# A change to a kernel

A Trainium2 kernel in raw Bass. Each change is traced through the code before it is run; then its result is given, and at the end why.

## The inputs

From the reference program:

~~~python
kernel_name = 'mk_perceiver_d1_seqx_r4_40e0aa'
~~~

The reference program's inputs, by name, type and shape:

~~~text
x: float32 [64, 32, 512]
ctx_512: float32 [64, 257, 128]
L0_xattn_Wq: float32 [2048, 512]
L0_xattn_w_kc_q: float32 [16, 128, 384]
L0_xattn_w_kc_kv: float32 [16, 128, 128]
L0_xattn_W_qr: float32 [16, 384, 64]
L0_xattn_W_kr: float32 [16, 128, 64]
L0_xattn_Wo: float32 [512, 2048]
L0_attn_basis_q: float32 [64, 512]
L0_attn_phase_q: float32 [512, 64]
L0_attn_amp_q: float32 [512, 64]
L0_attn_basis_k: float32 [64, 512]
L0_attn_phase_k: float32 [512, 64]
L0_attn_amp_k: float32 [512, 64]
L0_attn_basis_v: float32 [64, 512]
L0_attn_phase_v: float32 [512, 64]
L0_attn_amp_v: float32 [512, 64]
L0_attn_basis_o: float32 [64, 512]
L0_attn_phase_o: float32 [512, 64]
L0_attn_amp_o: float32 [512, 64]
L0_ffn_amp_w: float32 [512, 512]
L0_ffn_amp_b: float32 [512]
L0_ffn_ph_w: float32 [512, 512]
L0_ffn_ph_b: float32 [512]
L0_ffn_ent_w: float32 [2, 512, 2048]
L0_ffn_ent_b: float32 [2, 2048]
L0_ffn_ent_pw: float32 [2, 2048, 512]
L0_ffn_ent_pb: float32 [2, 512]
L0_ffn_path_w: float32 [2, 2, 512, 512]
L0_ffn_path_b: float32 [2, 2, 512]
L0_ffn_phase: float32 [2, 2, 512]
L0_ffn_ln3_g: float32 [2, 512]
L0_ffn_ln3_b: float32 [2, 512]
L0_ffn_ln4_g: float32 [2, 512]
L0_ffn_ln4_b: float32 [2, 512]
~~~

## The kernel

This version passes the check below. Parts that the changes do not touch are left out, as marked.

~~~python
from contextlib import ExitStack
import numpy as np
import concourse.bass as bass
from concourse import mybir
ALU = mybir.AluOpType
ACT = mybir.ActivationFunctionType
F32 = mybir.dt.float32
F32R = mybir.dt.float32r
AX_X = mybir.AxisListType.X
P = 128
B, S, D = 64, 32, 512
L, DC = 257, 128
# ... lines 13 to 16 left out
TILES = B * S // P
BT = P // S
# ... lines 19 to 24 left out
def wait(engine, sem, value):
    if isinstance(value, int) and value <= 0:
        return
    engine.wait_ge(sem, value)
# ... lines 29 to 41 left out
def low_part(nc, low, value, high):
    return nc.vector.tensor_tensor(low, value, high.bitcast(F32), ALU.subtract)
def query_path(nc, x_s, early, w_qr, w_kr, late, angle_q, centre_q, x1, spare, crossing, ident, eps, w_vo_dram, q_dram):
    with ExitStack() as ctx:
        sb = lambda n, s, dtype=F32: ctx.enter_context(nc.sbuf_tensor(n, s, dtype))
        pair = lambda n, s: [sb(f"{n}_{part}", s, F32R) for part in ("high", "low")]
        used = []
        def sem(name):
            handle = ctx.enter_context(nc.semaphore(name))
# ... lines 51 to 74 left out
        staged = x1[:, 8:16].rearrange("p t d -> p (t d)").rearrange("p (b h s) -> p b h s", b=B, h=2)
        qr_sb = spare[:, 2 * ROWS:2 * ROWS + 2 * B * G].rearrange("p (n b s) -> p n b s", n=2, b=B)
        w_vo = pair("b_w_vo", [P, 2, D])
        ps = ctx.enter_context(nc.psum_tensor("b_ps", [P, 8, D], F32))
        A_BANK, P_BANK, Q_BANK, QR_BANK, QC_BANK, VO_BANK = 0, 2, 3, 4, 5, 7
        x_loaded = [[sem(f"b_x_loaded{w}{u}") for u in range(4)] for w in range(2)]
        x_tallied, x_measured, x_rooted, x_inverted, x_offset, x_normed, x_turned, x_rounded, x_split = (
            sem(f"b_x_{n}") for n in ("tallied", "measured", "rooted", "inverted", "offset", "normed", "turned", "rounded", "split"))
# ... lines 83 to 92 left out
        block = ctx.enter_context(nc.Block())
# ... lines 94 to 196 left out
        def _(pool):
            pool.wait_ge(centre_loaded, 16)
            def turn_keys(i, e):
# ... lines 200 to 203 left out
                for n in range(2):
                    key = raw_early[:, ab, D + n * DQ:D + (n + 1) * DQ].rearrange("p (c k) -> p c k", c=CQ)
                    nc.gpsimd.tensor_tensor(turn_part[:, n], key, centre[:, 2 * v + n].unsqueeze(2).to_broadcast(shape),
                                            ALU.mult).then_inc(key_multiplied, 1)
# ... lines 208 to 215 left out
            crossing.rotate_first(nc, pool, spare[:, 2 * ROWS + 2 * B * G:2 * ROWS + 2 * B * G + 2 * L].rearrange("p (n l) -> p n l", n=2))
        @block.vector
        def _(dve):
# ... lines 219 to 225 left out
            def invert_group(g):
# ... lines 227 to 229 left out
                nc.vector.scalar_tensor_tensor(offset[:], moments[:, :, 0], -1.0, rstd[:], ALU.mult, ALU.mult).then_inc(x_offset, 1)
            def split_x(t):
                dve.wait_ge(x_rounded, t + 1)
                low_part(nc, x_place(x_t[1], t), flipped(t), x_place(x_t[0], t)).then_inc(x_split, 1)
            def split_keys(i, e):
                dve.wait_ge(key_rounded, 4 * i + e + 1)
                low_part(nc, key_parts[1][:, e], turned_raw[:, e % 2], key_parts[0][:, e]).then_inc(key_split, 1)
            def split_wq(i, ab):
                dve.wait_ge(wq_rounded, 2 * i + ab + 1)
                low_part(nc, wq_parts[1][:, ab], raw_early[:, ab, 0:D].rearrange("p (c k) -> p c k", c=CD), wq_parts[0][:, ab]).then_inc(wq_split, 1)
            def rotate(i, J, k):
# ... lines 241 to 247 left out
                nc.vector.tensor_tensor(rot[:, k % 2], weight, angles, ALU.mult).then_inc(rot_ready, 1)
            def split_rot(n, k):
                dve.wait_ge(rot_rounded, n + 1)
                wait(dve, multiplied, n - 1)
                low_part(nc, rot_parts[1][:, k % 2], rot[:, k % 2], rot_parts[0][:, k % 2]).then_inc(rot_split, 1)
# ... lines 253 to 258 left out
            def split_vo(i, J):
                dve.wait_ge(vo_rounded, 2 * i + J + 1)
                low_part(nc, w_vo[1][:, J], ps[:, VO_BANK], w_vo[0][:, J]).then_inc(vo_split, 1)
            def unit(i, J, final=False):
                U = 2 * i + J
                begins, ends = first(i) and J == 0, final and J == 1
                for k in range(4):
# ... lines 266 to 297 left out
                    if not (ends and k >= 2):
                        rotate(i + (k >= 2 and J == 1), J if k < 2 else 1 - J, (k + 2) % 4)
                    if not (ends and k == 3):
# ... lines 301 to 320 left out
        def _(pe):
            def turn_x(t):
                pe.wait_ge(x_normed, t + 1)
                wait(pe, x_split, t - 3 if t < 10 else t - 1)
                for c in range(CD):
                    last = nc.tensor.transpose(flipped(t)[:, c], xin[:, t // 4 % 2, t % 4, c * P:(c + 1) * P], ident[:])
# ... lines 327 to 353 left out
            def reduce(U, sign):
# ... lines 355 to 357 left out
                for s in range(G):
                    at = s if sign else G - 1 - s
                    for ab in range(2):
                        one = nc.tensor.matmul(ps[ab * R:(ab + 1) * R, QR_BANK, s * B:(s + 1) * B], m_sb[:, ab, sign, at * R:(at + 1) * R],
                                               q_sb[:, ab, sign, s * B:(s + 1) * B], start=True, stop=True)
# ... lines 363 to 419 left out
        def _(act):
# ... lines 421 to 427 left out
            def round_x(t):
                act.wait_ge(x_turned, t + 1)
                nc.scalar.activation(x_place(x_t[0], t), flipped(t), ACT.Copy).then_inc(x_rounded, 1)
            def round_keys(i, e):
                act.wait_ge(key_ready, 4 * i + e + 1)
                wait(act, multiplied, 8 * i + e - 3)
                nc.scalar.activation(key_parts[0][:, e], turned_raw[:, e % 2], ACT.Copy).then_inc(key_rounded, 1)
            def round_wq(i, ab):
                act.wait_ge(early_loaded[ab], 16 * (i + 1))
                wait(act, projected, 8 * i - 1 + ab)
                nc.scalar.activation(wq_parts[0][:, ab], raw_early[:, ab, 0:D].rearrange("p (c k) -> p c k", c=CD), ACT.Copy).then_inc(wq_rounded, 1)
            def round_rot(n, k):
                act.wait_ge(rot_ready, n + 1)
                wait(act, multiplied, n - 1)
                nc.scalar.activation(rot_parts[0][:, k % 2], rot[:, k % 2], ACT.Copy).then_inc(rot_rounded, 1)
            def copy_p(U, ab):
                act.wait_ge(multiplied, 4 * U + 2 * ab + 1)
                wait(act, m_stored, 4 * (U - 1) + 2 * ab + 2)
                nc.scalar.activation(p_sb[:, ab], ps[:, P_BANK], ACT.Copy).then_inc(p_copied, 1)
            def store_a(U, ab, sign):
                act.wait_ge(projected, 4 * U + 2 * sign + ab + 1)
                wait(act, reduced, 4 * (U - 1) + 2 * sign + 2)
                nc.scalar.activation(q_sb[:, ab, sign], ps[:, A_BANK + ab], ACT.Copy).then_inc(a_stored, 1)
            def store_qr(U, sign):
                act.wait_ge(reduced, 4 * U + 2 * sign + 2)
                wait(act, carried, 4 * (U - 1) + 2 * sign + 2)
                nc.scalar.activation(qr_sb[:, sign].rearrange("p b s -> p s b"), ps[:, QR_BANK].rearrange("p (s b) -> p s b", s=G),
                                     ACT.Copy).then_inc(qr_stored, 1)
            def store_qc(U, J, sign):
                base = BASES[J][sign]
                for ab in range(2):
                    act.wait_ge(carried, 4 * U + 2 * sign + ab + 1)
                    nc.scalar.activation(staged[:, :, ab, base:base + G], ps[:, QC_BANK + ab].rearrange("p (b s) -> p b s", b=B),
                                         ACT.Copy).then_inc(qc_stored, 1)
            def store_vo(i, J):
                act.wait_ge(vo_done, 2 * i + J + 1)
                wait(act, w_vo_out[J], 32 * i)
                nc.scalar.activation(w_vo[0][:, J], ps[:, VO_BANK], ACT.Copy).then_inc(vo_rounded, 1)
# ... lines 466 to 471 left out
            def unit(i, J, final=False):
                U = 2 * i + J
                begins, ends = first(i) and J == 0, final and J == 1
# ... lines 475 to 517 left out
                if not ends:
# ... lines 519 to 559 left out
class Crossing:
    def __init__(self, nc, ctx, cache_t, rope_kv):
        sb = lambda n, s: ctx.enter_context(nc.sbuf_tensor(n, s, F32))
        sem = lambda n: ctx.enter_context(nc.semaphore(n))
# ... lines 564 to 568 left out
        self.q = ctx.enter_context(nc.sbuf_tensor("c_q_first", [P, 2, H * S], F32R))
# ... lines 570 to 575 left out
        self.shared = [ctx.enter_context(nc.sbuf_tensor(f"c_shared_{part}", [P, H * D], F32R)) for part in ("high", "low")]
# ... lines 577 to 582 left out
        half = DC // 2
# ... lines 584 to 596 left out
    def rotate_first(self, nc, pool, part):
        pool.wait_ge(self.table_loaded, 16)
        pool.wait_ge(self.raw_loaded[0], 48)
        nc.gpsimd.tensor_tensor(part[:, 0], self.raw[0], self.table[:, 0], ALU.mult).then_inc(self.pool_chained, 1)
        nc.gpsimd.tensor_tensor(part[:, 1], self.swapped[0], self.table[:, 1], ALU.mult).then_inc(self.pool_chained, 1)
# ... lines 602 to 609 left out
def cross_attention(nc, crossing, holo, x, q_dram, w_vo_dram, ends_dram, x1, spare, stat, ident, eps, half_pi, left_counted):
    with ExitStack() as ctx:
        sb = lambda n, s, dtype=F32: ctx.enter_context(nc.sbuf_tensor(n, s, dtype))
        pair = lambda n, s: [sb(f"{n}_{part}", s, F32R) for part in ("high", "low")]
        sem = lambda n: ctx.enter_context(nc.semaphore(n))
        CH = H // HG
        STEPS = 2 * BT
        PAIRS = 2 * B
        END = L - 1
# ... lines 619 to 624 left out
        kv_t = [a[:, 0:L] for a in kv_even]
        kv = pair("c_kv", [P, BT, 2, P])
        q_later = sb("c_q", [P, BT - 2, H * S], F32R)
        q = [crossing.q[:, u] for u in range(2)] + [q_later[:, u] for u in range(BT - 2)]
        q_high = sb("c_q_high", [P, 2, H * S], F32R)
        keys = pair("c_key", [P, 2, LE])
        peak = sb("c_peak", [P, 2, 2])
        total = sb("c_total", [P, 2, 2])
        inverse = sb("c_inverse", [P, 2, 2])
        e = sb("c_e", [P, 2, 2, L])
        e_t = pair("c_e_t", [P, 2, 2, H * S])
        ends = sb("c_ends", [P, 2, CH])
        ends_spread = sb("c_ends_spread", [P, 2, P * CH])
        whole = sb("c_whole", [P, 2, H * S])
        mixed = pair("c_mixed", [P, 2, H, BT, S])
        w_vo, w_vo_loaded = crossing.w_vo, crossing.w_vo_loaded
        scratch = sb("c_scratch", [P, D])
        row_sum, neg_mean, squares = (sb(f"c_{n}", [P, 1]) for n in ("row_sum", "neg_mean", "squares"))
        sc_ps = ctx.enter_context(nc.psum_tensor("c_sc_ps", [P, 4, D], F32))
# ... lines 644 to 650 stand in the diff
        kv_turned, kv_rounded, kv_split = (sem(f"c_{n}") for n in ("kv_turned", "kv_rounded", "kv_split"))
        scored, peaked, exped, normed = sem("c_scored"), sem("c_peaked"), sem("c_exped"), sem("c_normed")
        turned, et_rounded, et_split, dve_chained = sem("c_turned"), sem("c_et_rounded"), sem("c_et_split"), sem("c_dve_chained")
        ended = sem("c_ended")
        ends_stored, ends_back = ([sem(f"c_{n}{v}") for v in range(2)] for n in ("ends_stored", "ends_back"))
        mix_done, mix_taken, mix_rounded, mix_split = (sem(f"c_{n}") for n in ("mix_done", "mix_taken", "mix_rounded", "mix_split"))
        warmed, rooted, inverted = sem("c_warmed"), sem("c_rooted"), sem("c_inverted")
        holo_loaded, holo_stepped, holo_cosined, holo_weighed = (sem(f"c_holo_{n}") for n in ("loaded", "stepped", "cosined", "weighed"))
        out_done, out_free, centred, squared, kept = (sem(f"c_{n}") for n in ("out_done", "out_free", "centred", "squared", "kept"))
        block = ctx.enter_context(nc.Block())
        q_in = q_dram.rearrange("b d h s -> b d (h s)")
        x_tiles = x.rearrange("(t p) d -> t p d", p=P)
        staged = x1[:, TILES // 2:].rearrange("p t d -> p (t d)").rearrange("p (b x) -> p b x", b=B)
        def queries_in(u, t):
            return 32 * (t + 1)
# ... lines 666 to 673 left out
        def known(i, least):
            return not isinstance(i, int) or i >= least
        @block.sync
        def _(sp):
            def spread_ends(i, u):
# ... lines 679 to 681 left out
                sp.wait_ge(ended, 2 * b + 2)
                sp.dma_start(ends_dram[at].rearrange("b p c -> p (b c)"), ends[:, v]).then_inc(ends_stored[v], 16)
                sp.wait_ge(ends_stored[v], 32 * i + 16 * (u // 2) + 16)
                sp.dma_start(ends_spread[:, v], ends_dram[at].rearrange("b p c -> b (p c)").to_broadcast([P, P * CH])).then_inc(ends_back[v], 16)
            def tile(i, w):
                for u in range(BT):
# ... lines 688 to 695 left out
                    if known(i, 1):
# ... lines 697 to 703 left out
            sp.wait_ge(rotated_, B)
            holo.load(sp, holo_loaded)
            for u in range(BT):
                spread_ends(TILES - 1, u)
            sp.wait_ge(x_loaded, 16 * TILES)
        @block.gpsimd
        def _(pool):
            pool.sem_clear(left_counted)
            pool.wait_ge(table_loaded, 16)
            def rotate(b, u, tile_of_b):
                pool.wait_ge(raw_loaded[u % 2], 48 * (2 * tile_of_b + u // 2 + 1))
                nc.gpsimd.tensor_tensor(part[:, 0], raw[u % 2], table[:, 0], ALU.mult).then_inc(pool_chained, 1)
                nc.gpsimd.tensor_tensor(part[:, 1], swapped[u % 2], table[:, 1], ALU.mult).then_inc(pool_chained, 1)
                pool.wait_ge(pool_chained, 2 * b + 2)
                wait(pool, scored, 2 * (b - BT) + 2)
                wait(pool, kv_turned, b - BT + 1)
# ... lines 720 to 731 stand in the diff
                                        mixed[0][:, w, :, u].bitcast(F32), ALU.subtract).then_inc(mix_split, 1)
            def split_queries(b, u):
                pool.wait_ge(q_rounded, b + 1)
                nc.gpsimd.tensor_tensor(q[u], q[u].bitcast(F32), q_high[:, u % 2].bitcast(F32), ALU.subtract).then_inc(q_split, 1)
            def split_keys(b, u):
                pool.wait_ge(key_rounded, b + 1)
                nc.gpsimd.tensor_tensor(keys[1][:, u % 2], kv_even[u], keys[0][:, u % 2].bitcast(F32), ALU.subtract).then_inc(key_split, 1)
            nc.gpsimd.memset(kv_later[:, :, L:], 0.0).then_inc(crossing.padded, 1)
            split_keys(0, 0)
            split_queries(0, 0)
            pool.wait_ge(crossing.padded, 2)
            rotate(1, 1, 0)
            split_keys(1, 1)
# ... lines 745 to 753 stand in the diff
                        rotate(b + 2, (u + 2) % BT, i + (u + 2) // BT)
                    if half == 1 and not (isinstance(b, int) and b + 2 >= B):
                        split_queries(b + 2, (u + 2) % BT)
                    if half == 1 and (u or known(i, 1)):
                        split_mixed(b - 1, (u - 1) % BT, w if u else 1 - w)
            in_tiles(pool, tile)
            split_mixed(B - 1, BT - 1, 1)
        @block.vector
        def _(dve):
            def find_peak(n, v):
                dve.wait_ge(scored, n + 1)
                wait(dve, exped, n - 1)
                nc.vector.tensor_reduce(peak[:, v], sc_ps[:, 2 * v:2 * v + 2, 0:L], AX_X, ALU.max, negate=True).then_inc(peaked, 1)
            def normalise(n, v):
                dve.wait_ge(exped, n + 1)
                wait(dve, ended, n - 1)
# ... lines 770 to 782 stand in the diff
                dve.wait_ge(ends_back[v], 32 * i + 16 * (u // 2) + 16)
                wait(dve, mix_split, b - 1)
                spread = ends_spread[:, v].rearrange("p (x c) -> p c x", c=CH)
                by_chunk = lambda a: a.rearrange("p (c x) -> p c x", c=CH)
                nc.vector.scalar_tensor_tensor(by_chunk(whole[:, v]), spread, kv_t[u][:, END:L], by_chunk(mix_ps[:]),
                                               ALU.mult, ALU.add).then_inc(mix_taken, 1)
            def add_out(t):
                dve.wait_ge(x_loaded, 16 * (t + 1))
                dve.wait_ge(out_done, t + 1)
                wait(dve, kept, t)
                row = x1[:, bass.ds(t, 1)].rearrange("p t d -> p (t d)")
                nc.vector.scalar_tensor_tensor(row, out_ps[:], 1.0, row, ALU.mult, ALU.add, accum_out=row_sum[:]).then_inc(out_free, 1)
                dve.wait_ge(out_free, t + 1)
                nc.vector.tensor_scalar(neg_mean[:], row_sum[:], -1.0 / D, None, ALU.mult).then_inc(centred, 1)
            def keep_moments(t):
                dve.wait_ge(squared, t + 1)
                nc.vector.tensor_copy(stat[:, 0, bass.ds(t, 1)], neg_mean[:])
                nc.vector.tensor_copy(stat[:, 1, bass.ds(t, 1)], squares[:]).then_inc(kept, 1)
            def tile(i, w):
                for j in range(STEPS):
                    n, u, half = STEPS * i + j, j // 2, j % 2
                    b = BT * i + u
# ... lines 805 to 817 stand in the diff
                        keep_moments(i - 2)
# ... lines 819 to 824 stand in the diff
            flat = lambda a: a.rearrange("p n l -> p (n l)")
            parts = [(phase[:, 0:D], flat(crossing.raw_pair)[:, 0:D]), (phase[:, D:2 * D], flat(crossing.swapped_pair)[:, 0:D]),
                     (phase[:, 2 * D:], flat(table[:])[:, 0:HOLO - 2 * D])]
            for angle, turns in parts:
                nc.vector.tensor_scalar(turns, angle, 1.0 / (2 * PI), MAGIC, ALU.mult, ALU.add).then_inc(holo_stepped, 1)
            dve.wait_ge(holo_stepped, 3)
            for angle, turns in parts:
                nc.vector.tensor_scalar(turns, turns, MAGIC, None, ALU.subtract).then_inc(holo_stepped, 1)
            for n, turn in enumerate((TURN_HI, TURN_LO)):
                dve.wait_ge(holo_stepped, 3 * n + 6)
                for angle, turns in parts:
                    nc.vector.scalar_tensor_tensor(angle, turns, -turn, angle, ALU.mult, ALU.add).then_inc(holo_stepped, 1)
            add_end(TILES - 1, BT - 1)
            dve.wait_ge(rooted, 1)
            nc.vector.reciprocal(stat[:, 1, 0:TILES - 2], stat[:, 1, 0:TILES - 2]).then_inc(inverted, 1)
# ... lines 840 to 842 left out
            nc.vector.tensor_tensor(holo.amp, holo.amp, holo.phase, ALU.mult).then_inc(holo_weighed, 1)
# ... lines 844 to 848 left out
        def _(act):
            def exponential(n, v):
                act.wait_ge(peaked, n + 1)
                wait(act, turned, n - 1)
                wait(act, ended, n - 1)
                for c in range(2):
                    last = nc.scalar.activation(e[:, v, c], sc_ps[:, 2 * v + c, 0:L], ACT.Exp, bias=peak[:, v, c:c + 1],
                                                accum_out=total[:, v, c:c + 1])
                last.then_inc(exped, 1)
            def round_turned(n, b, u, half):
                act.wait_ge(turned, n + 1)
                if half == 0:
                    wait(act, mix_done, b - 1)
                nc.scalar.activation(e_t[0][:, u % 2, :, 2 * P * half:2 * P * (half + 1)], et_ps[:].rearrange("p (k x) -> p k x", k=2),
                                     ACT.Copy).then_inc(et_rounded, 1)
# ... lines 864 to 870 stand in the diff
                nc.scalar.activation(q_high[:, u % 2], q[u].bitcast(F32), ACT.Copy).then_inc(q_rounded, 1)
            def round_keys(b, u):
                act.wait_ge(rotated_, b + 1)
                wait(act, scored, 2 * b - 2)
                nc.scalar.activation(keys[0][:, u % 2], kv_even[u], ACT.Copy).then_inc(key_rounded, 1)
            def round_mixed(b, u, t, w):
                act.wait_ge(mix_taken, b + 1)
                if u == 0:
                    wait(act, out_done, t - 1)
                nc.scalar.activation(mixed[0][:, w, :, u], whole[:, u % 2].rearrange("p (h s) -> p h s", h=H), ACT.Copy).then_inc(mix_rounded, 1)
            def square_row(t):
                act.wait_ge(centred, t + 1)
                row = x1[:, bass.ds(t, 1)].rearrange("p t d -> p (t d)")
                if isinstance(t, int) and t == 0:
                    act.wait_ge(warmed, 1)
                nc.scalar.activation(scratch[:], row, ACT.Square, bias=neg_mean[:], accum_out=squares[:]).then_inc(squared, 1)
            def tile(i, w):
                for j in range(STEPS):
                    n, u, half = STEPS * i + j, j // 2, j % 2
                    b = BT * i + u
                    if not (isinstance(n, int) and n == PAIRS - 1):
                        exponential(n + 1, 1 - half)
                    round_turned(n, b, u, half)
                    if half == 0:
                        round_kv(b, u)
                    if half == 1 and (u or known(i, 1)):
                        round_mixed(b - 1, (u - 1) % BT, i if u else i - 1, w if u else 1 - w)
                    if not (isinstance(b, int) and b + 2 >= B):
                        if half == 0:
                            round_queries(b + 2, (u + 2) % BT, i + (u + 2) // BT)
                        else:
                            round_keys(b + 2, (u + 2) % BT)
                    if j == 3 and known(i, 2):
                        square_row(i - 2)
            nc.scalar.activation(scratch[:, 0:1], ident[:, 0:1], ACT.Exp).then_inc(warmed, 1)
            round_keys(0, 0)
            round_queries(0, 0, 0)
            exponential(0, 0)
            round_keys(1, 1)
            round_queries(1, 1, 0)
            in_tiles(act, tile)
            round_mixed(B - 1, BT - 1, TILES - 1, 1)
            act.wait_ge(holo_stepped, 12)
            nc.scalar.activation(holo.phase, holo.phase, ACT.Abs).then_inc(holo_cosined, 1)
            act.wait_ge(holo_cosined, 1)
            nc.scalar.activation(holo.phase, holo.phase, ACT.Sin, bias=half_pi[:], scale=-1.0).then_inc(holo_cosined, 1)
            act.wait_ge(kept, TILES - 2)
            nc.scalar.activation(stat[:, 1, 0:TILES - 2], stat[:, 1, 0:TILES - 2], ACT.Sqrt, bias=eps[:], scale=1.0 / D).then_inc(rooted, 1)
            for t in (TILES - 2, TILES - 1):
                square_row(t)
        @block.tensor
        def _(pe):
            def score(n, b, t, u, half):
                if half == 0:
                    pe.wait_ge(q_split, b + 1)
                    pe.wait_ge(key_split, b + 1)
                wait(pe, exped, n - 1)
                for c in range(2):
                    at = slice((2 * half + c) * P, (2 * half + c + 1) * P)
                    last = multiply_parts(nc, sc_ps[:, 2 * half + c, 0:LE], [q_high[:, u % 2, at], q[u][:, at]], [a[:, u % 2] for a in keys], True, True)
                last.then_inc(scored, 1)
            def turn_weights(n, half):
                pe.wait_ge(normed, n + 1)
                wait(pe, et_split, n)
                for c in range(2):
                    for k in range(2):
                        last = nc.tensor.transpose(et_ps[:, (2 * k + c) * P:(2 * k + c + 1) * P], e[:, half, c, k * P:(k + 1) * P], ident[:])
# ... lines 938 to 946 stand in the diff
                pe.wait_ge(kv_split, b + 1)
                wait(pe, mix_taken, b)
                for k in range(2):
                    last = multiply_parts(nc, mix_ps[:], [a[:, u, k] for a in kv], [a[:, u % 2, k] for a in e_t], k == 0, k == 1)
                last.then_inc(mix_done, 1)
            def project(t, w, heads):
                if heads[0] == 0:
                    pe.wait_ge(mix_split, BT * (t + 1))
                    wait(pe, out_free, t)
                for h in heads:
                    if h in crossing.W_VO_GROUPS:
                        pe.wait_ge(w_vo_loaded[crossing.W_VO_GROUPS.index(h)], 32)
                    last = multiply_parts(nc, out_ps[:], [a[:, w, h].rearrange("p b s -> p (b s)") for a in mixed],
                                          [a[:, h] for a in w_vo], h == 0, h == H - 1)
                if heads[-1] == H - 1:
                    last.then_inc(out_done, 1)
            shares = {3: range(0, 3), 4: range(3, 4), 5: range(4, 7), 6: range(7, 8), 7: range(8, 11),
                      0: range(11, 12), 1: range(12, 15), 2: range(15, 16)}
            def tile(i, w):
                for j in range(STEPS):
                    n, u, half = STEPS * i + j, j // 2, j % 2
                    b = BT * i + u
                    if not (isinstance(n, int) and n == PAIRS - 1):
                        ahead = (j + 1) % STEPS
                        t = i + (j + 1) // STEPS
                        score(n + 1, BT * t + ahead // 2, t, ahead // 2, ahead % 2)
                    turn_weights(n, half)
                    if half == 0:
                        turn_kv(b, u)
                    if j >= 3 and known(i, 1):
                        project(i - 1, 1 - w, shares[j])
                    if j < 3 and known(i, 2):
                        project(i - 2, w, shares[j])
                    if half == 0 and (u or known(i, 1)):
                        mix(b - 1, (u - 1) % BT)
            score(0, 0, 0, 0, 0)
            in_tiles(pe, tile)
            mix(B - 1, BT - 1)
            project(TILES - 2, 0, range(11, H))
            project(TILES - 1, 1, range(H))
def head_of(hh):
    chunk, k = divmod(hh, HG)
    return 8 * (chunk // 2) + 2 * k + chunk % 2
def self_attention(nc, x1, stat, holo, basis_t, bias, ident, eps, loads):
    with ExitStack() as ctx:
        sb = lambda n, s: ctx.enter_context(nc.sbuf_tensor(n, s, F32))
        sem = lambda n: ctx.enter_context(nc.semaphore(n))
        HH = 16
# ... lines 995 to 1004 left out
        peak, total, inverse = (sb(f"d_{n}", [P, 2, HH]) for n in ("peak", "total", "inverse"))
# ... lines 1006 to 1010 left out
        ps = ctx.enter_context(nc.psum_tensor("d_ps", [P, 8, D], F32))
        T_BANK, R_BANK, U_BANK, S_BANK, P_BANK, Z_BANK = 0, 1, 2, 4, 5, 6
        fetched, normed, turned, turned_out = sem("d_fetched"), sem("d_normed"), sem("d_turned"), sem("d_turned_out")
# ... lines 1014 to 1025 left out
        block = ctx.enter_context(nc.Block())
        def row_of(t):
            return x1[:, bass.ds(t, 1)].rearrange("p t d -> p (t d)")
        def copy_blocks(engine, batches):
            for b in batches:
                at = slice(b * S, (b + 1) * S)
                out, in_ = e_t[at, :, at], ps[at, P_BANK].rearrange("p (h s) -> p h s", h=HH)
                last = nc.vector.tensor_copy(out, in_) if engine == "dve" else nc.scalar.activation(out, in_, ACT.Copy)
# ... lines 1034 to 1048 left out
        def _(pool):
            def body(i):
                for v in range(2):
# ... lines 1052 to 1059 left out
                    nc.gpsimd.tensor_tensor(xn[:, v], xn[:, v], stat[:, 1, bass.ds(t, 1)].to_broadcast([P, D]), ALU.mult).then_inc(normed, 1)
            repeat(pool, TURNS, body)
        @block.tensor
        def _(pe):
            def turn_input(t, v):
                pe.wait_ge(normed, t + 1)
                wait(pe, turned_out, t)
                for c in range(CD):
                    last = nc.tensor.transpose(ps[:, T_BANK, c * P:(c + 1) * P], xn[:, v, c * P:(c + 1) * P], ident[:])
# ... lines 1069 to 1101 left out
            def turn_weights(t, v):
                pe.wait_ge(weighed, t + 1)
                wait(pe, added, t)
                for c in range(HG):
                    last = nc.tensor.transpose(ps[:, P_BANK, c * P:(c + 1) * P],
                                               e[:, v, 4 * c:4 * c + 4].rearrange("p b s -> p (b s)"), ident[:])
# ... lines 1108 to 1156 left out
        def _(dve):
# ... lines 1158 to 1165 left out
            def weigh(t, v):
# ... lines 1167 to 1169 left out
                nc.vector.reciprocal(inverse[:, v], total[:, v]).then_inc(inverted, 1)
                dve.wait_ge(inverted, t + 1)
                nc.vector.tensor_tensor(e[:, v], e[:, v], inverse[:, v].unsqueeze(2).to_broadcast([P, HH, S]), ALU.mult).then_inc(weighed, 1)
# ... lines 1173 to 1191 left out
            def add(t):
                dve.wait_ge(out_done, t + 1)
                nc.vector.scalar_tensor_tensor(row_of(t), ps[:, P_BANK], 1.0, row_of(t), ALU.mult, ALU.add,
                                               accum_out=row_sum[:]).then_inc(added, 1)
                dve.wait_ge(added, t + 1)
                nc.vector.tensor_scalar(neg_mean[:], row_sum[:], -1.0 / D, None, ALU.mult).then_inc(centred, 1)
# ... lines 1198 to 1205 left out
            nc.vector.tensor_scalar(score_w[:].rearrange("p (t r) j -> p r t j", r=4),
                                    ps[0:HARM, 2:6, 0:4 * HARM].rearrange("p r (t j) -> p r t j", t=4),
                                    float(np.float32(1.0) / np.sqrt(np.float32(HD))), None, ALU.mult).then_inc(score_w_out, 1)
# ... lines 1209 to 1213 left out
        def _(act):
            def take_input(t):
                act.wait_ge(turned, t + 1)
                wait(act, reduced_done, t)
                nc.scalar.activation(xn_t[:], ps[:, T_BANK].rearrange("p (c x) -> p c x", c=CD), ACT.Copy).then_inc(turned_out, 1)
            def take_reduced(t, v):
                act.wait_ge(reduced_done, t + 1)
                wait(act, scored, t - 1)
                nc.scalar.activation(reduced[:, v], ps[:, R_BANK, 0:P], ACT.Copy)
                for parity in range(2):
                    at = slice(parity * HARM, (parity + 1) * HARM)
                    last_key = nc.scalar.activation(keys[at, v, :, parity], ps[at, R_BANK, P:2 * P].rearrange("p (b s) -> p b s", b=BT), ACT.Copy)
# ... lines 1226 to 1230 left out
            def step(t, v, new=True, mid=True, old=True, ahead=True):
                if new:
                    act.wait_ge(u_done, 2 * t + 1)
                    wait(act, scored, t)
                    nc.scalar.activation(u_sb[:, 0], ps[:, U_BANK].rearrange("p (k b s) -> p b k s", k=HG, b=BT), ACT.Copy).then_inc(u_out_a, 1)
# ... lines 1236 to 1247 left out
                if mid:
                    act.wait_ge(ro_done, 2 * t)
                    wait(act, out_done, t - 1)
                    nc.scalar.activation(ro_sb, ps[:, P_BANK, 0:P], ACT.Copy).then_inc(ro_out, 1)
                if new:
                    act.wait_ge(z_done, 2 * t + 2)
                    wait(act, ro_done, 2 * t)
                    nc.scalar.activation(z_sb[:, 8:16].rearrange("p h j -> p (h j)"), ps[:, Z_BANK + 1], ACT.Copy).then_inc(z_out_a, 1)
# ... lines 1256 to 1260 left out
            for r in range(4):
                for c in range(2):
                    nc.scalar.activation(places[:, c, r % 2, :, r // 2],
                                         ps[HARM:2 * HARM, VALUE_BANKS[r], c * 2 * HARM:(c + 1) * 2 * HARM].rearrange("p (k j) -> p k j", k=2),
                                         ACT.Copy).then_inc(value_w_out, 1)
# ... lines 1266 to 1272 left out
class FoldLoads:
    def __init__(self, nc, ctx, paths, ent_in, ent_out, path, columns):
        sb = lambda n, s: ctx.enter_context(nc.sbuf_tensor(n, s, F32))
        sem = lambda n: ctx.enter_context(nc.semaphore(n))
# ... lines 1277 to 1293 left out
def fold_weights(nc, loads, path, rows, x2, stat, eps, spare, half_pi, folded, bias, out_norm, ident, gate):
    PH = LAYERS + LAYERS * PW
    with ExitStack() as ctx:
        sb = lambda n, s: ctx.enter_context(nc.sbuf_tensor(n, s, F32))
        sem = lambda n: ctx.enter_context(nc.semaphore(n))
# ... lines 1299 to 1306 left out
        ps = ctx.enter_context(nc.psum_tensor("f_ps", [P, CD, D], F32))
        bias_ps = ctx.enter_context(nc.psum_tensor("f_bias_ps", [P, 2 * LAYERS, D], F32))
# ... lines 1309 to 1314 left out
        block = ctx.enter_context(nc.Block())
# ... lines 1316 to 1348 left out
        def _(pool):
# ... lines 1350 to 1354 left out
            for l in range(LAYERS):
                pool.wait_ge(paths_loaded, 16 * (l + 1))
                for p in range(PW):
                    mod = phases[:, l * PW + p].unsqueeze(1).to_broadcast([P, CD, D])
                    nc.gpsimd.tensor_tensor(paths[:, p], paths[:, p], mod, ALU.mult).then_inc(pool_chained, 1)
# ... lines 1360 to 1395 left out
        def _(act):
# ... lines 1397 to 1402 left out
            for n, j in enumerate(STAGES):
                for m in range(CD):
                    if j % 2 == 0:
                        act.wait_ge(block_done, CD * (j // 2) + m + 1)
                        nc.scalar.activation(raw[:, 0, m], ps[:, m], ACT.Copy).then_inc(copied, 1)
                    act.wait_ge(gained, CD * n + m + 1)
                    nc.scalar.activation(folded[0][:, j, m], raw[:, j % 2, m], ACT.Copy).then_inc(rounded, 1)
        @block.vector
        def _(dve):
# ... lines 1412 to 1416 left out
            def sum_entangled(l, ks):
                for k in ks:
# ... lines 1419 to 1423 left out
                    nc.vector.scalar_tensor_tensor(sum_, right[:, slot], at, sum_, ALU.mult, ALU.add).then_inc(accumulated, 1)
                    dve.wait_ge(accumulated, l * CF + k + 1)
            def split_matrix(j, n, m):
                dve.wait_ge(rounded, CD * n + m + 1)
                low_part(nc, folded[1][:, j, m], raw[:, j % 2, m], folded[0][:, j, m]).then_inc(split, 1)
            def finish(j, n):
                matrix = raw[:, j % 2]
                for m in range(CD):
# ... lines 1432 to 1436 left out
                    link(nc.vector.tensor_tensor(square, square, ident[:], ALU.add))
                    link(nc.vector.scalar_tensor_tensor(acc[:, j], matrix[:, m], col[:, OFFSET + j * CD + m:OFFSET + j * CD + m + 1],
                                                        acc[:, j], ALU.mult, ALU.add))
                    nc.vector.tensor_scalar(matrix[:, m], matrix[:, m], col[:, GAIN + j * CD + m:GAIN + j * CD + m + 1], None, ALU.mult).then_inc(gained, 1)
# ... lines 1441 to 1454 left out
            link(nc.vector.tensor_scalar(turns, phases[:], 1.0 / (2 * PI), MAGIC, ALU.mult, ALU.add))
            link(nc.vector.tensor_scalar(turns, turns, MAGIC, None, ALU.subtract))
            link(nc.vector.scalar_tensor_tensor(flat(phases[:]), flat(turns), -TURN_HI, flat(phases[:]), ALU.mult, ALU.add))
            link(nc.vector.scalar_tensor_tensor(flat(phases[:]), flat(turns), -TURN_LO, flat(phases[:]), ALU.mult, ALU.add))
            dve.wait_ge(cosined, 2)
            nc.vector.tensor_scalar(phases[:], phases[:], float(np.sqrt(2.0)), None, ALU.mult).then_inc(modulated, 1)
            dve.wait_ge(modulated, 1)
            for l in range(LAYERS):
                for p in range(PW):
                    at = slice(32 * p, 32 * p + 1)
                    nc.vector.tensor_tensor(acc[at, 2 * l + 1], acc[at, 2 * l + 1], phases[at, l * PW + p], ALU.mult).then_inc(rows_weighed, 1)
# ... lines 1466 to 1476 left out
class GateWeights:
    def __init__(self, nc, ctx, paths, gate_w, gate_b):
        self.gate_w, self.gate_b = gate_w, gate_b
        self.angle, self.sigma = paths[:, 0], paths[:, 1]
        self.bias = ctx.enter_context(nc.sbuf_tensor("e_gb", [P, 2, CD], F32))
        self.tiles = ctx.enter_context(nc.sbuf_tensor("e_xn", [P, 4, D], F32))
        self.loaded, self.fetched, self.normed = (ctx.enter_context(nc.semaphore(f"e_{n}")) for n in ("loaded", "fetched", "normed"))
# ... lines 1484 to 1487 left out
    def normalise_first(self, nc, pool, x2, stat):
        for u in range(4):
            nc.gpsimd.tensor_tensor(self.tiles[:, u], x2[:, u], stat[:, 0, u:u + 1].to_broadcast([P, D]), ALU.add).then_inc(self.fetched, 1)
            pool.wait_ge(self.fetched, u + 1)
            nc.gpsimd.tensor_tensor(self.tiles[:, u], self.tiles[:, u], stat[:, 1, u:u + 1].to_broadcast([P, D]), ALU.mult).then_inc(self.normed, 1)
        pool.wait_ge(self.normed, 4)
def feed_forward(nc, x2, stat, gate, spare, folded, bias, out_norm, eps, half_pi, ident, out):
    with ExitStack() as ctx:
        sb = lambda n, s, dtype=F32: ctx.enter_context(nc.sbuf_tensor(n, s, dtype))
        pair = lambda n, s: [sb(f"{n}_{part}", s, F32R) for part in ("high", "low")]
        sem = lambda n: ctx.enter_context(nc.semaphore(n))
        G, STEPS = 4, 4
        UNITS, TURNS = G * STEPS, TILES // G
# ... lines 1501 to 1511 left out
        turn_ps = ctx.enter_context(nc.psum_tensor("e_turn_ps", [P, 2, D], F32))
        input_ps = ctx.enter_context(nc.psum_tensor("e_input_ps", [P, 2, D], F32))
        mm_ps = ctx.enter_context(nc.psum_tensor("e_mm_ps", [P, 4, D], F32))
        preset = sem("e_preset")
        fetched, normed, x_turned, x_turned_out = gate.fetched, gate.normed, sem("e_x_turned"), sem("e_x_turned_out")
# ... lines 1517 to 1523 left out
        block = ctx.enter_context(nc.Block())
# ... lines 1525 to 1547 left out
        def _(pool):
            nc.gpsimd.memset(minus_quarter[:], -PI / 4).then_inc(preset, 1)
            def normalise_tiles(i):
                for u in range(G):
# ... lines 1552 to 1555 left out
                    nc.gpsimd.tensor_tensor(xn[:, u], xn[:, u], stat[:, 1, bass.ds(t, 1)].to_broadcast([P, D]), ALU.mult).then_inc(normed, 1)
# ... lines 1557 to 1561 left out
            def body(i, final=False):
# ... lines 1563 to 1565 left out
                for u in range(G - final):
                    pool.wait_ge(y_normed, UNITS * i + MM + u + 1)
                    nc.gpsimd.tensor_tensor(y[:, u], y[:, u], out_norm[:, 0], ALU.mult).then_inc(gained, 1)
# ... lines 1569 to 1575 left out
        def _(pe):
            def turn_input(i, u):
                t = G * i + u
                pe.wait_ge(normed, t + 1)
                wait(pe, x_split, t - 1)
                for c in range(CD):
                    last = nc.tensor.transpose(input_ps[:, u % 2, c * P:(c + 1) * P], xn[:, u, c * P:(c + 1) * P], ident[:])
# ... lines 1583 to 1596 left out
            def multiply(i, q, final):
# ... lines 1598 to 1604 left out
                else:
                    pe.wait_ge(y_split, MM * i + q - G + 1)
                    if j < STEPS - 1 or final:
# ... lines 1608 to 1614 left out
            def turn_y(i, q):
                pe.wait_ge(y_normed, UNITS * i + q + 1)
                wait(pe, y_split, MM * i + q - 1)
                for c in range(CD):
                    last = nc.tensor.transpose(turn_ps[:, q % 2, c * P:(c + 1) * P], y[:, q % G, c * P:(c + 1) * P], ident[:])
# ... lines 1620 to 1639 left out
        def _(act):
            def round_weights(which, f, raw):
                nc.scalar.activation(tile_of(weights[0][:, which], f), tile_of(raw, f), ACT.Copy).then_inc(weights_rounded, 1)
            def round_input(i, u):
# ... lines 1644 to 1646 left out
                nc.scalar.activation(tile_of(xn_t[0], u), input_ps[:, u % 2].rearrange("p (c x) -> p c x", c=CD), ACT.Copy).then_inc(x_turned_out, 1)
# ... lines 1648 to 1660 left out
            def round_gated(i, u):
# ... lines 1662 to 1664 left out
                nc.scalar.activation(tile_of(h_t[0], u), tile_of(angle, u), ACT.Copy).then_inc(h_rounded, 1)
            def store_turned(i, q):
# ... lines 1667 to 1669 left out
                nc.scalar.activation(tile_of(h_t[0], u), turn_ps[:, q % 2].rearrange("p (c x) -> p c x", c=CD), ACT.Copy).then_inc(y_out, 1)
# ... lines 1671 to 1704 left out
        def _(dve):
            def split_weights(which, f, raw):
                dve.wait_ge(weights_rounded, CD * which + f + 1)
                low_part(nc, tile_of(weights[1][:, which], f), tile_of(raw, f), tile_of(weights[0][:, which], f)).then_inc(weights_split, 1)
            def split_input(i, u):
                dve.wait_ge(x_turned_out, G * i + u + 1)
                low_part(nc, tile_of(xn_t[1], u), input_ps[:, u % 2].rearrange("p (c x) -> p c x", c=CD), tile_of(xn_t[0], u)).then_inc(x_split, 1)
            def apply_gates(i):
                dve.wait_ge(sined, i + 1)
                for f in range(CD):
                    dve.wait_ge(sigmad, CD * i + f + 1)
                    nc.vector.scalar_tensor_tensor(angle[:, f], angle[:, f], float(np.sqrt(2.0)), sigma[:, f], ALU.mult, ALU.mult).then_inc(h_ready, 1)
            def split_gated(i, u):
                dve.wait_ge(h_rounded, G * i + u + 1)
                low_part(nc, tile_of(h_t[1], u), tile_of(angle, u), tile_of(h_t[0], u)).then_inc(h_split, 1)
            def split_turned(i, q):
                u = q % G
                dve.wait_ge(y_out, MM * i + q + 1)
                low_part(nc, tile_of(h_t[1], u), turn_ps[:, q % 2].rearrange("p (c x) -> p c x", c=CD), tile_of(h_t[0], u)).then_inc(y_split, 1)
            def take(i, q):
# ... lines 1725 to 1731 left out
                nc.vector.scalar_tensor_tensor(y[:, u], mm_ps[:, q % 4], 1.0, bias[:, j], ALU.mult, ALU.add, accum_out=total[:, u:u + 1]).then_inc(biased, 1)
                dve.wait_ge(biased, n + 1)
                nc.vector.tensor_scalar(neg_mean[:, u:u + 1], total[:, u:u + 1], -1.0 / D, None, ALU.mult).then_inc(centred, 1)
            def normalise(i, q):
# ... lines 1736 to 1739 left out
                nc.vector.tensor_scalar(y[:, u], y[:, u], neg_mean[:, u:u + 1], rstd[:, u:u + 1], ALU.add, ALU.mult).then_inc(y_normed, 1)
# ... lines 1741 to 1781 left out
            nc.vector.tensor_tensor(y[:, G - 1], y[:, G - 1], out_norm[:, 0], ALU.mult).then_inc(gained, 1)
            add_row(TURNS - 1, G - 1)
def perceiver_block(nc, x, x_s, cache_t, early, w_qr, w_kr, late, angle_q, centre_q, rope_kv, amp_nat, phase_nat, basis_t, basis_o, amp_o, phase_o,
                    ent_in, ent_out, path, columns, rows, gate_w, gate_b, out):
    q_dram = nc.dram_tensor("carried_queries", (B, DC, H, S), F32, kind="Internal").ap()
    w_vo_dram = [nc.dram_tensor(f"output_weights_{part}", (P, H, D), F32, kind="Internal").ap() for part in ("high", "low")]
    ends_dram = nc.dram_tensor("end_weights", (B, P, H // HG), F32, kind="Internal").ap()
    with ExitStack() as ctx:
        sb = lambda n, s: ctx.enter_context(nc.sbuf_tensor(n, s, F32))
        ident = sb("ident", [P, P])
# ... lines 1792 to 1794 left out
        ready = ctx.enter_context(nc.semaphore("ident_ready"))
        with nc.Block() as block:
            @block.gpsimd
            def _(pool):
                nc.gpsimd.memset(ident[:], 0.0).then_inc(ready, 1)
# ... lines 1800 to 1802 left out
                nc.gpsimd.affine_select(out=ident[:], in_=ident[:], compare_op=ALU.not_equal, fill=1.0,
# ... lines 1804 to 1808 left out
        with ExitStack() as scope:
            crossing = Crossing(nc, scope, cache_t, rope_kv)
            used = query_path(nc, x_s, early, w_qr, w_kr, late, angle_q, centre_q, x1, spare, crossing, ident, eps, w_vo_dram, q_dram)
            left_counted = range(min(used), max(used) + 1)
            cross_attention(nc, crossing, holo, x, q_dram, w_vo_dram, ends_dram, x1, spare, stat, ident, eps, half_pi, left_counted)
        folded = [ctx.enter_context(nc.sbuf_tensor(f"folded_{part}", [P, 4, CD, D], F32R)) for part in ("high", "low")]
# ... lines 1815 to 1817 left out
        with ExitStack() as fold_scope:
            loads = FoldLoads(nc, fold_scope, paths, ent_in, ent_out, path, columns)
            self_attention(nc, x1, stat, holo, basis_t, bias, ident, eps, loads)
            fold_weights(nc, loads, path, rows, x1, stat, eps, spare, half_pi, folded, bias, out_norm, ident, gate)
        feed_forward(nc, x1, stat, gate, spare, folded, bias, out_norm, eps, half_pi, ident, out)
# ... lines 1823 to 1828 left out
def kernel(**inputs):
# ... lines 1830 to 1856 left out
    arrays = {
        "x": g["x"].reshape(B * S, D), "x_s": g["x"].transpose(1, 0, 2).reshape(B * S, D), "cache_t": g["ctx_512"].transpose(0, 2, 1),
# ... lines 1859 to 1872 left out
    out = nc.dram_tensor("out", (B * S, D), F32, kind="ExternalOutput").ap()
    perceiver_block(nc, *args, out)
    result = run_bass_kernel_spmd(nc, [arrays], core_ids=[0])
    return result.results[0]["out"].reshape(B, S, D)
~~~

## The check

Each version is built for the chip and then run in the instruction-level simulator with its race detector on. The run must end, and the outputs must be finite and agree with the reference within bounds. A version can fail by a data race, a semaphore race, a deadlock, NaN or inf, wrong values, a read of memory that it has not written, or a refusal by the build. The simulator fills memory that was never written with NaN and refuses most reads of bytes that still belong to an earlier tile.

## Change 1, to the kernel above

~~~diff
--- before.py
+++ after.py
@@ -644,7 +644,7 @@
         et_ps = ctx.enter_context(nc.psum_tensor("c_et_ps", [P, D], F32))
         mix_ps = ctx.enter_context(nc.psum_tensor("c_mix_ps", [P, D], F32))
         out_ps = ctx.enter_context(nc.psum_tensor("c_out_ps", [P, D], F32))
-        kv_ps = ctx.enter_context(nc.psum_tensor("c_kv_ps", [P, D], F32))
+        kv_ps = ctx.enter_context(nc.psum_tensor("c_kv_ps", [P, 2, 2, P], F32))
         x_loaded = sem("c_x_loaded")
         q_loaded, rotated_, pool_chained = crossing.q_loaded, crossing.rotated, crossing.pool_chained
         q_rounded, q_split, key_rounded, key_split = (sem(f"c_{n}") for n in ("q_rounded", "q_split", "key_rounded", "key_split"))
@@ -720,12 +720,6 @@
                 wait(pool, mix_taken, b - BT + 1)
                 nc.gpsimd.tensor_tensor(kv_t[u], part[:, 0], part[:, 1], ALU.add).then_inc(rotated_, 1)
                 pool.wait_ge(rotated_, b + 1)
-            def keep_ends(n, i, u, half):
-                pool.wait_ge(normed, n + 1)
-                v = u % 2
-                if half == 0:
-                    wait(pool, ends_stored[v], 32 * i + 16 * (u // 2))
-                nc.gpsimd.tensor_tensor(ends[:, v, 2 * half:2 * half + 2], e[:, half, :, END], inverse[:, half], ALU.mult).then_inc(ended, 1)
             def split_mixed(b, u, w):
                 pool.wait_ge(mix_rounded, b + 1)
                 nc.gpsimd.tensor_tensor(mixed[1][:, w, :, u], whole[:, u % 2].rearrange("p (h s) -> p h s", h=H),
@@ -745,9 +739,8 @@
             split_queries(1, 1)
             def tile(i, w):
                 for j in range(STEPS):
-                    n, u, half = STEPS * i + j, j // 2, j % 2
+                    u, half = j // 2, j % 2
                     b = BT * i + u
-                    keep_ends(n, i, u, half)
                     if half == 0 and not (isinstance(b, int) and (b == 0 or b + 1 >= B)):
                         split_keys(b + 1, (u + 1) % BT)
                     if half == 0 and not (isinstance(b, int) and b + 2 >= B):
@@ -770,13 +763,18 @@
                 nc.vector.reciprocal(inverse[:, v], total[:, v]).then_inc(dve_chained, 1)
                 dve.wait_ge(dve_chained, n + 1)
                 nc.vector.tensor_tensor(e[:, v, :, 0:END], e[:, v, :, 0:END], inverse[:, v].unsqueeze(2).to_broadcast([P, 2, END]), ALU.mult).then_inc(normed, 1)
+            def keep_ends(n, i, u, half):
+                v = u % 2
+                if half == 0:
+                    wait(dve, ends_stored[v], 32 * i + 16 * (u // 2))
+                nc.vector.tensor_tensor(ends[:, v, 2 * half:2 * half + 2], e[:, half, :, END], inverse[:, half], ALU.mult).then_inc(ended, 1)
             def split_turned(n, u, half):
                 dve.wait_ge(et_rounded, n + 1)
                 at = slice(2 * P * half, 2 * P * (half + 1))
                 low_part(nc, e_t[1][:, u % 2, :, at], et_ps[:].rearrange("p (k x) -> p k x", k=2), e_t[0][:, u % 2, :, at]).then_inc(et_split, 1)
             def split_kv(b, u):
                 dve.wait_ge(kv_rounded, b + 1)
-                low_part(nc, kv[1][:, u], kv_ps[:, 0:2 * P].rearrange("p (k x) -> p k x", k=2), kv[0][:, u]).then_inc(kv_split, 1)
+                low_part(nc, kv[1][:, u], kv_ps[:, u % 2], kv[0][:, u]).then_inc(kv_split, 1)
             def add_end(i, u):
                 b, v = BT * i + u, u % 2
                 dve.wait_ge(mix_done, b + 1)
@@ -805,13 +803,14 @@
                     more = not (isinstance(n, int) and n == PAIRS - 1)
                     if more:
                         find_peak(n + 1, 1 - half)
+                    keep_ends(n, i, u, half)
+                    if half == 0 and (u or known(i, 1)):
+                        split_kv(b - 1, (u - 1) % BT)
                     if half == 1 and (u or known(i, 1)):
                         add_end(i - (u == 0), (u - 1) % BT)
                     if more:
                         normalise(n + 1, 1 - half)
                     split_turned(n, u, half)
-                    if half == 0:
-                        split_kv(b, u)
                     if j == 2 and known(i, 2):
                         add_out(i - 2)
                     if j == 4 and known(i, 2):
@@ -819,6 +818,7 @@
             find_peak(0, 0)
             normalise(0, 0)
             in_tiles(dve, tile)
+            split_kv(B - 1, BT - 1)
             dve.wait_ge(holo_loaded, 80)
             dve.wait_ge(rotated_, B)
             phase = holo.phase
@@ -864,7 +864,7 @@
             def round_kv(b, u):
                 act.wait_ge(kv_turned, b + 1)
                 wait(act, mix_done, b - BT + 1)
-                nc.scalar.activation(kv[0][:, u], kv_ps[:, 0:2 * P].rearrange("p (k x) -> p k x", k=2), ACT.Copy).then_inc(kv_rounded, 1)
+                nc.scalar.activation(kv[0][:, u], kv_ps[:, u % 2], ACT.Copy).then_inc(kv_rounded, 1)
             def round_queries(b, u, t):
                 act.wait_ge(q_loaded[u], queries_in(u, t))
                 wait(act, scored, 2 * b - 2)
@@ -938,9 +938,9 @@
                 last.then_inc(turned, 1)
             def turn_kv(b, u):
                 pe.wait_ge(rotated_, b + 1)
-                wait(pe, kv_split, b)
+                wait(pe, kv_split, b - 1)
                 for k in range(2):
-                    last = nc.tensor.transpose(kv_ps[:, k * P:(k + 1) * P], kv_t[u][:, k * P:(k + 1) * P], ident[:])
+                    last = nc.tensor.transpose(kv_ps[:, u % 2, k], kv_t[u][:, k * P:(k + 1) * P], ident[:])
                 last.then_inc(kv_turned, 1)
             def mix(b, u):
                 pe.wait_ge(et_split, 2 * b + 2)
~~~

### Trace

1. The hunks in order:
 - `kv_ps` goes from `[P, D]` to `[P, 2, 2, P]`, in PSUM.
 - Pool's `keep_ends` is removed, with its waits on `normed` and `ends_stored[v]`.
 - Pool's `tile` drops the call and the name `n`.
 - DVE gains `keep_ends`, which writes `ends` and increments `ended`, without the wait on `normed`.
 - `split_kv` reads `kv_ps[:, u % 2]`.
 - DVE's `tile` calls `keep_ends(n, ...)` after `find_peak`, then `split_kv(b - 1, ...)` at half 0. The old `split_kv(b, u)` after `split_turned` goes.
 - `split_kv(B - 1, BT - 1)` follows the loop.
 - `round_kv` reads `kv_ps[:, u % 2]`.
 - `turn_kv` waits `kv_split` at b - 1 instead of b and writes `kv_ps[:, u % 2, k]`.

2. Size of `kv_ps`: 2 × 2 × 128 × 4 = 2048 bytes per partition, the same as 512 × 4. It is one bank. The other tensors take 4 (`sc_ps`) + 1 + 1 + 1 banks, so all eight stay in use. Half 0 is bytes 0 to 1023 and half 1 is bytes 1024 to 2047 of that single bank. BT is 128 / 32 = 4, so b and u have the same parity and the halves alternate without a break across tiles.

3. Does moving `keep_ends` lose an order on its inputs? It reads `e[:, half, :, END]` and `inverse[:, half]`. `normalise(n, v)` ran one trip earlier on the same engine, waited `exped` >= n + 1, and waited `dve_chained` >= n + 1 after the reciprocal. So both inputs are complete. The multiply in `normalise` writes only `0:END`, so column END is untouched. The missing wait on `normed` costs nothing.

4. Can the next users overwrite too soon? `exponential(n)` waits `ended` >= n - 1, which covers `keep_ends(n - 2)`, the previous user of that slot. `normalise(n)` waits the same value. In trip n it is `normalise(n + 1)` that runs and needs `ended` = n, which `keep_ends(n - 1)` gave in the trip before. No self-wait remains open.

5. Can the wait on `ends_stored` block DVE forever? For i = 1, u = 0 it needs 32, that is both stores of v = 0 in tile 0. `add_end(0, 2)`, run at u = 3, half 1, already waited `ends_back[0]` >= 32, and that DMA is issued after the second store completed. For i = 0, u = 2 it needs 16, and `add_end(0, 0)` at u = 1 had waited `ends_back[0]` >= 16. It is met on arrival.

6. Does Pool lean on the removed `normed` wait? `rotate` waits `scored`, `kv_turned` and `mix_taken` before it overwrites `kv_t[u]`. `split_mixed` waits `mix_rounded`, `split_keys` waits `key_rounded`, and `split_queries` waits `q_rounded`. Each guard stands alone. `n` is not used in the remaining printed lines of Pool's loop.

7. Do the `kv_split` counts allow progress? In trip (b, half 0) PE issues `score(n + 1)`, `turn_weights(n)`, `turn_kv(b)`, then `mix(b - 1)`, which needs `kv_split` >= b. DVE gives that value in the same trip by `split_kv(b - 1)`, after `find_peak(n + 1)`, whose `scored` comes from the score ahead of all these. `turn_kv(b)` needs only b - 1, given in trip b - 1. First trip: b = 0 has no split, and b = 1 needs `kv_split` >= 0, which is skipped. Last: `split_kv(63)` after the loop serves `mix(63)`, and `add_end(TILES - 1, BT - 1)` comes later in DVE's order. There is no cycle.

8. Are the bytes of each half protected? `turn_kv(2)` writes half 0 and waits `kv_split` >= 1, so `split_kv(0)` has read it. `split_kv(0)` itself waited `kv_rounded` >= 1, so ACT is finished too. By bytes there is no overlap.

9. Is the bank protected? Take b = 5, n = 10. `turn_kv(5)` waits `rotated_` >= 6 and `kv_split` >= 4. That last value is `split_kv(3)`, run in trip b = 4. `split_kv(4)` runs on DVE in the trip of b = 5 and reads half 0 of the same bank, all 128 partitions, while `turn_kv(5)` writes half 1.
 Other orders to test: `turn_weights(10)` ahead of `turn_kv(5)` waits `normed` >= 11, from `normalise(10)` in DVE's trip 9, and `et_split` >= 10, from `split_turned(9)`, also trip 9. Both precede `split_kv(4)` on DVE and say nothing of its end. `score(11)` waits `exped` >= 10, older still. In the other direction, `split_kv(4)` waits only `kv_rounded` >= 5, and its predecessor `find_peak(11)` waits `scored` >= 12, incremented before the transposes. `keep_ends(10)` adds `ends_stored[1]`, which does not follow `turn_kv(5)`. Nothing orders the pair.

10. Does that matter at disjoint columns? The Trainium skill's PSUM page states that two engines on one bank and quadrant at once raise a collision, even on disjoint columns, and that colliding reads return wrong data. The old wait `kv_split` >= b kept PE out of the bank until DVE had finished. The new value opens exactly this window. The timing also favours it: `score(11)` releases DVE's `find_peak(11)`, while PE goes on through four transposes to `turn_kv(5)`, so the two streams run side by side on every b.

11. A second pair: `round_kv(5)` on ACT waits `kv_turned` >= 6 and `mix_done` >= 2, neither after `split_kv(4)`. ACT and DVE may thus read the one bank together, which the same page also counts as a collision. `round_kv(4)` against `turn_kv(5)` is ordered: `normed` >= 11 needs `exponential(10)`, which follows `round_kv(4)` in ACT's strict queue.

12. Operands: PE still writes 128 fp32 columns per transpose inside one bank. DVE's `low_part` has one PSUM input. `ends` gets a `[P, 2]` product from SBUF inputs starting at partition 0. All are legal.

13. Weighing: the move of `keep_ends` and the counts hold, and no byte is overwritten early. What stays open is the shared bank: `turn_kv(b)` and `split_kv(b - 1)`, and also `split_kv(b - 1)` and `round_kv(b)`, are unordered on one bank and its quadrants in almost every batch. The forecast is a PSUM bank conflict, reported as a race.

Verdict before the run: it fails with a data race (chance of passing: 20 in 100).

### Result

The version failed with a data race.

~~~text
PsumBankConflict: PSUM bank conflict (core 0): PE WRITE(c_kv_ps) and the earlier DVE READ(c_kv_ps) both use PSUM bank 7, partitions 0-31, and nothing orders them: the earlier instruction is DVE instruction #328 and engine PE is only synchronized with DVE instructions through #325.
Prior Instruction I-3262 : DVE TensorTensor wait:S[c_kv_rounded]>=1 out=[dt.float32r@c_kv_low_set:[[1024, 128], [1, 256]]] in=[dt.float32@c_kv_ps_set:[[512, 128], [1, 256]], dt.float32@c_kv_high_set:[[1024, 128], [1, 256]]] op=AluOpType.subtract  update:S[c_kv_split]++1
Current Instruction I-4966 :  PE Matmult wait:S[c_rotated]>=2 out=[dt.float32@c_kv_ps_set+256:[[512, 128], [1, 128]]] in=[dt.float32@ident_set:[[128, 128], [1, 128]], dt.float32@c_kv_t_set:[[774, 128], [1, 128]]] start_tensor_calc=True stop_tensor_calc=True is_transpose=True tile_size=(128, 128) tile_position=(0, 0) 
~~~

## Trying a fix

Step 9 found it: the message pairs `turn_kv(1)` (`c_rotated`>=2, offset 256) with `split_kv(0)` (DVE #328) in bank 7, while PE is ordered only through #325. With all eight banks taken, PE must wait `kv_split` >= b; that also orders step 11's `round_kv(b)`.

~~~diff
--- before.py
+++ after.py
@@ -939,5 +939,5 @@
             def turn_kv(b, u):
                 pe.wait_ge(rotated_, b + 1)
-                wait(pe, kv_split, b - 1)
+                wait(pe, kv_split, b)
                 for k in range(2):
                     last = nc.tensor.transpose(kv_ps[:, u % 2, k], kv_t[u][:, k * P:(k + 1) * P], ident[:])
~~~

`turn_kv(b)` now follows `split_kv(b - 1)`, and `round_kv(b)` follows through `kv_turned`, so no two engines meet in the bank. The new risk is a deadlock: `split_kv(b - 1)` sits behind `find_peak(n + 1)` and `keep_ends(n)`. Their `scored` comes from the score before `turn_kv(b)`, `ends_stored` is already met, and `round_kv(b - 1)` belongs to an earlier trip. No cycle appears; a fault in left-out lines remains possible. Chance of passing: 90 in 100.

The patched version passed the check.

The run confirms that waiting `kv_split` >= b clears the reported conflict and does not deadlock; the patched version was not run on a chip. It is a cure: the write now follows the read. It gives up overlap between PE and DVE on the two halves; `keep_ends` on DVE and the later `split_kv` stay. Calling `turn_kv(b, u)` after `mix(b - 1, ...)`, which itself waits `kv_split` >= b, is another place.

## Why change 1 failed

The deciding rule comes from the message and from the PSUM page of the Trainium skill: order engines by bank and quadrant, not by address. Before the change, the transposes waited for the previous batch's `split_kv`, which kept the write behind the read. A chip would be harmed whenever the accesses overlap: the same page measures `PSUM_COLLISION` and wrong read data even at disjoint columns. How often they overlap was not measured.

The trace in hindsight. The forecast was right. Steps 9 and 10 decided it, by the same pair at b = 5 that the message names at b = 1.

Step 10's "side by side on every b" is false: trip b = 0 has no `split_kv`, so the loop offers 63 such pairs, b = 1 to 63. That they overlap in time was a guess; the message shows only that nothing orders them.

Step 11's second pair, `split_kv(b - 1)` against `round_kv(b)`, is unordered by the printed waits but is not in the message. The patched version does not have it: `round_kv(b)` needs `kv_turned` >= b + 1, and `turn_kv(b)` needs `kv_split` >= b.

The message bears out step 9's pair only; the counts of steps 4, 5 and 7 hold when recounted.

To carry over. When a PSUM buffer is split into two halves and the writer's wait is loosened by one, check whether both halves lie in one bank and share a quadrant: there, disjoint columns do not let two engines access the bank at once, two reads included.
